# Rescheduling of the normalisation-statistics and low-part work of the three convolutions across PE, ACT, DVE and Pool in the steady-state cycle

A Trainium2 kernel in raw Bass, reviewed for correctness before it was run.

## The reference

~~~python
import numpy as np
import jax
import jax.numpy as jnp
def _softmax(x, axis=-1):
    return jax.nn.softmax(x, axis=axis)
def _gelu(x):
    return jax.nn.gelu(x, approximate=True)
def _silu(x):
    return jax.nn.silu(x)
def _sigmoid(x):
    return jax.nn.sigmoid(x)
def _layernorm(x, axis=-1, eps=1e-05):
    m = jnp.mean(x, axis=axis, keepdims=True)
    v = jnp.var(x, axis=axis, keepdims=True)
    return (x - m) / jnp.sqrt(v + eps)
def _scatter_add(tgt, idx, src, axis=0):
    return tgt.at[idx].add(src)
def _segment_sum(src, seg, n):
    return jax.ops.segment_sum(src, seg, n)
kernel_name = 'mk_conv_preact_d4_conv_nchw16_r4_758e38'
def setup_inputs(seed: int=0):
    np.random.seed(seed)
    _w = jnp.asarray
    def _rec_inputs():
        import jax
        import jax.numpy as jnp
        _gk = jax.random.key(seed)
        x = -7.109e-05 + 0.9999 * jax.random.normal(jax.random.fold_in(_gk, 1), (8, 16, 128, 128), jnp.float32)
        return x
    x = _rec_inputs()
    def _L0_conv_setup():
        import jax, jax.numpy as jnp
        import numpy as np
        B, CIN, COUT, H, W = (16, 16, 16, 128, 128)
        KH, KW = (3, 3)
        STRIDE = 1
        PAD = 1
        key = jax.random.key(seed)
        k1, k2, k3 = jax.random.split(key, 3)
        std_w = 6.0 / (CIN + COUT)
        x = jax.random.normal(k1, (B, CIN, H, W), dtype=jnp.float32)
        weights = jax.random.uniform(k2, (COUT, CIN, KH, KW), dtype=jnp.float32, minval=-std_w, maxval=std_w)
        biases = jax.random.uniform(k3, (COUT,), dtype=jnp.float32, minval=-std_w, maxval=std_w)
        return {'x': x, 'weights': weights, 'biases': biases}
    _L0_conv_all = _L0_conv_setup()
    _L0_conv_in = {k: v for k, v in _L0_conv_all.items() if k in ('weights', 'biases')}
    del _L0_conv_all
    def _L1_conv_setup():
        import jax, jax.numpy as jnp
        import numpy as np
        key = jax.random.key(seed)
        W = jax.random.normal(key, (16, 16, 32, 32), dtype=jnp.float32)
        return {'W': W, 'num_iters': 5}
    _L1_conv_all = _L1_conv_setup()
    _L1_conv_in = {k: v for k, v in _L1_conv_all.items() if k in ()}
    del _L1_conv_all
    def _L2_conv_setup():
        import jax, jax.numpy as jnp
        import numpy as np
        K_SIZE = 3
        PAD = K_SIZE // 2
        def _diag_L(n, k):
            half = k // 2
            d = np.zeros(n, dtype=np.float32)
            d[:half] = 1.0
            d[n - half:] = 1.0
            if 2 * half < k:
                d[half] = 1.0
            return d
        def _circular_pad(w, H, W, k, p):
            w = jnp.roll(jnp.pad(jnp.flip(w, -1), ((0, 0), (0, 0), (0, 0), (0, W - k))), -p, axis=-1)
            w = jnp.roll(jnp.pad(jnp.flip(w, -2), ((0, 0), (0, 0), (0, H - k), (0, 0))), -p, axis=-2)
            return w
        key = jax.random.key(seed)
        kx, kw = jax.random.split(key)
        x = jax.random.normal(kx, (16, 16, 64, 64), dtype=jnp.float32)
        weight = jax.random.normal(kw, (16, 16, 3, 3), dtype=jnp.float32) * (2.0 / (16 * 9)) ** 0.5
        return {'x': x, 'weight': weight}
    _L2_conv_all = _L2_conv_setup()
    _L2_conv_in = {k: v for k, v in _L2_conv_all.items() if k in ('weight',)}
    del _L2_conv_all
    def _L3_conv_setup():
        import jax, jax.numpy as jnp
        import numpy as np
        KERNEL_SIZE = 3
        STRIDE = 1
        PADDING = 1
        key = jax.random.key(seed)
        k1, k2 = jax.random.split(key)
        x = jax.random.normal(k1, (16, 16, 128, 128), dtype=jnp.float32)
        K = jax.random.normal(k2, (3, 3, 16, 16), dtype=jnp.float32)
        return {'x': x, 'K': K}
    _L3_conv_all = _L3_conv_setup()
    _L3_conv_in = {k: v for k, v in _L3_conv_all.items() if k in ('K',)}
    del _L3_conv_all
    return {'x': x, 'L0_conv_weights': _L0_conv_in['weights'], 'L0_conv_biases': _L0_conv_in['biases'], 'L2_conv_weight': _L2_conv_in['weight'], 'L3_conv_K': _L3_conv_in['K']}
def reference(x, L0_conv_weights, L0_conv_biases, L2_conv_weight, L3_conv_K):
    import jax
    import jax.numpy as jnp
    def _L0_conv_ref(x, weights, biases):
        import jax, jax.numpy as jnp
        import numpy as np
        B, CIN, COUT, H, W = (16, 16, 16, 128, 128)
        KH, KW = (3, 3)
        STRIDE = 1
        PAD = 1
        out = jax.lax.conv_general_dilated(x, weights, window_strides=(STRIDE, STRIDE), padding=((PAD, PAD), (PAD, PAD)), dimension_numbers=('NCHW', 'OIHW', 'NCHW'))
        return out + biases[None, :, None, None]
    def _L1_conv_ref(W, num_iters):
        import jax, jax.numpy as jnp
        import numpy as np
        n = W.shape[-1]
        absW = jnp.abs(W)
        norm1 = jnp.max(jnp.sum(absW, axis=-2), axis=-1)
        norminf = jnp.max(jnp.sum(absW, axis=-1), axis=-1)
        scale = (norm1 * norminf)[..., None, None]
        X = jnp.swapaxes(W, -1, -2) / scale
        two_I = 2.0 * jnp.eye(n, dtype=W.dtype)
        for _ in range(num_iters):
            X = jnp.matmul(X, two_I - jnp.matmul(W, X))
        return X
    def _L2_conv_ref(x, weight):
        import jax, jax.numpy as jnp
        import numpy as np
        K_SIZE = 3
        PAD = K_SIZE // 2
        def _diag_L(n, k):
            half = k // 2
            d = np.zeros(n, dtype=np.float32)
            d[:half] = 1.0
            d[n - half:] = 1.0
            if 2 * half < k:
                d[half] = 1.0
            return d
        def _circular_pad(w, H, W, k, p):
            w = jnp.roll(jnp.pad(jnp.flip(w, -1), ((0, 0), (0, 0), (0, 0), (0, W - k))), -p, axis=-1)
            w = jnp.roll(jnp.pad(jnp.flip(w, -2), ((0, 0), (0, 0), (0, H - k), (0, 0))), -p, axis=-2)
            return w
        B, Ci, H, W = x.shape
        k, p = (K_SIZE, PAD)
        w_pad = _circular_pad(weight, H, W, k, p)
        dL = jnp.asarray(np.outer(_diag_L(H, k), _diag_L(W, k)))
        Lw = jnp.fft.fft2(w_pad * dL)
        Kx = jnp.fft.ifft2(x, norm='ortho')
        z = jnp.einsum('oihw,bihw->bohw', Lw, Kx)
        y = jnp.fft.fft2(z, norm='ortho')
        return jnp.real(y).astype(x.dtype)
    def _L3_conv_ref(x, K):
        import jax, jax.numpy as jnp
        import numpy as np
        KERNEL_SIZE = 3
        STRIDE = 1
        PADDING = 1
        k = KERNEL_SIZE
        C = x.shape[1]
        O = K.shape[-1]
        Kw = K.reshape(k * k * C, O).reshape(C, k, k, O)
        Kw = jnp.transpose(Kw, (1, 2, 0, 3))
        y = jax.lax.conv_general_dilated(x, Kw, window_strides=(STRIDE, STRIDE), padding=[(PADDING, PADDING), (PADDING, PADDING)], dimension_numbers=('NCHW', 'HWIO', 'NCHW'))
        P = x.shape[-1] + 2 * PADDING
        n_loop = len(range(0, P - k, STRIDE))
        out_size = (P - k) // STRIDE + 1
        idx = jnp.arange(out_size)
        m = (idx < n_loop).astype(y.dtype)
        y = y * m[:, None] * m[None, :]
        return y
    def _gn(v, G=8, eps=1e-05):
        B_, C_, H_, W_ = v.shape
        g = v.reshape(B_, G, C_ // G, H_, W_)
        m = jnp.mean(g, axis=(2, 3, 4), keepdims=True)
        s = jnp.var(g, axis=(2, 3, 4), keepdims=True)
        return ((g - m) / jnp.sqrt(s + eps)).reshape(v.shape)
    def _ln_c(v, eps=1e-06):
        m = jnp.mean(v, axis=1, keepdims=True)
        s = jnp.var(v, axis=1, keepdims=True)
        return (v - m) / jnp.sqrt(s + eps)
    def _ln_t(v, eps=1e-05):
        m = jnp.mean(v, axis=-1, keepdims=True)
        s = jnp.var(v, axis=-1, keepdims=True)
        return (v - m) / jnp.sqrt(s + eps)
    def _to_tokens(v):
        B_, C_, H_, W_ = v.shape
        return v.reshape(B_, C_, H_ * W_).transpose(0, 2, 1)
    def _from_tokens(t, like):
        B_, C_, H_, W_ = like.shape
        return t.transpose(0, 2, 1).reshape(B_, C_, H_, W_)
    x = x + _L0_conv_ref(_gn(x), L0_conv_weights, L0_conv_biases)
    x = x + _L1_conv_ref(_gn(x), 5)
    x = x + _L2_conv_ref(_gn(x), L2_conv_weight)
    x = x + _L3_conv_ref(_gn(x), L3_conv_K)
    return x
_drawn_inputs = setup_inputs
def setup_inputs(seed=0):
    import zlib
    import numpy as np
    out = dict(_drawn_inputs(seed))
    spreads = {}
    factors = {}
    for name, (base, spread) in spreads.items():
        noise = np.random.default_rng([zlib.crc32(name.encode()), seed]).standard_normal(out[name].shape)
        drawn = base * np.exp(spread * noise) if base else spread * noise
        out[name] = jnp.asarray(drawn.astype(out[name].dtype))
    for name, factor in factors.items():
        out[name] = (out[name] * factor).astype(out[name].dtype)
    return out
~~~

## The kernel before

This version passed the check below.

Parts that the change does not touch are left out, as marked.

~~~python
import concourse.bass as bass
import numpy as np
from concourse import mybir
from contextlib import ExitStack
B, C, H, W = 8, 16, 128, 128
G = 8
GC = C // G
EPS = 1e-5
TAPS = 3
WIN = 8
OUT_ROWS = WIN - TAPS + 1
NBLK = -(-H // OUT_ROWS)
LAST_ROW = H + 1 - WIN
OP = OUT_ROWS * C
FULL = (NBLK - 1) * OUT_ROWS
SPLIT_G = [(0, 4), (4, 4), (8, 4), (12, 4), (16, 4), (20, 2)]
NG = len(SPLIT_G)
WN = TAPS * OP
NMAT = 4
ROUNDS = C // (2 * NMAT)
NCHK = C // NMAT
STEPS = 5
K_IDENT = 0
K_SELM = K_IDENT + 128
K_SELL = K_SELM + 128
K_RES = K_SELL + 128
K_TAP = K_RES + WN
K_HOT = K_TAP + TAPS * OUT_ROWS
K_EDGE = K_HOT + G
K_ALL = K_EDGE + 4
# ... lines 31 to 61 left out
def wait(eng, sem, value):
    if isinstance(value, int) and value <= 0:
        return
    eng.wait_ge(sem, value)
def build(nc, x, w0, b0, w2, w3, consts, y, rows_dram):
    f32, f32r = mybir.dt.float32, mybir.dt.float32r
    ALU, ACT, AX = mybir.AluOpType, mybir.ActivationFunctionType, mybir.AxisListType
    ctx = ExitStack()
    with ctx:
        def sb(name, shape, dt=f32):
            return ctx.enter_context(nc.sbuf_tensor(name, shape, dt))
        def pb(name, shape):
            return ctx.enter_context(nc.psum_tensor(name, shape, f32))
        def sem(name):
            return ctx.enter_context(nc.semaphore(name))
# ... lines 77 to 125 left out
        x1 = sb("x1", [H, C, W])
        x2 = sb("x2", [H, C, W])
        DN = sb("DN", [H, C, W])
        st = sb("st", [128, G, 6])
        dev = sb("dev", [128, 2, G * 2])
        tB = sb("tB", [128, 6, G])
        tC = sb("tC", [128, 6, G])
        pick = sb("pick", [128, 2, G])
        R = [[sb(f"R{s}{j}", [128, NMAT, 128]) for j in range(2)] for s in range(2)]
        V = [sb(f"V{ch}", [128, NMAT, 128]) for ch in range(NCHK)]
        U = [sb(f"U{ch}", [128, NMAT, 128]) for ch in range(NCHK)]
# ... lines 137 to 146 left out
        s_x1 = sem("x1_rows_loaded")
        sB_bn, sB_sum, sB_ve, sB_sd, sB_ready = (sem(f"rows_B_{n}") for n in ("stat", "sum", "var", "sqrt", "ready"))
        sC_bn, sC_sum, sC_ve, sC_sd, sC_ready = (sem(f"rows_C_{n}") for n in ("stat", "sum", "var", "sqrt", "ready"))
        s_chainB = sem("chain_B")
        s_chainC = sem("chain_rows_C")
        s_DN = sem("DN_ready")
        s_T = sem("transposed")
# ... lines 154 to 168 left out
        s_xs = sem("x2_stored")
        s_x2 = sem("x2_ready")
        s_ycol = sem("y_column_ready")
        s_y = sem("y_stored")
# ... lines 173 to 202 left out
        def store_x2(sp, b, ch):
            if ch == 0:
                wait(sp, cC.s_win, at(16 * n_x2, b))
            sp.wait_ge(s_x2, at(NCHK, b, ch + 1))
            cs = slice(NMAT * ch, NMAT * (ch + 1))
            sp.dma_start(rows_dram[1:H + 1, cs, :], x2[:, cs, :]).then_inc(s_xs, 16)
        def store_x2_edges(sp, b):
            sp.wait_ge(s_x2, at(NCHK, b, NCHK))
            sp.dma_start(rows_dram[0:1, :, :], x2[H - 1:H, :, :]).then_inc(s_xs, 16)
            sp.dma_start(rows_dram[H + 1:H + 2, :, :], x2[0:1, :, :]).then_inc(s_xs, 16)
        def load_x2(sp, b, g):
            if g == 0:
# ... lines 215 to 249 left out
        def newton(dve, link, inv, ve, sd, t1, t2):
# ... lines 251 to 254 left out
            link(dve.tensor_tensor(inv, t1, t2, ALU.mult))
        class Chain:
            def __init__(self, eng, s, per, b, done=0):
                self.eng, self.s, self.per, self.b, self.n = eng, s, per, b, done
# ... lines 259 to 265 left out
        NWIN = 1 + 6 + 5 + 2
        def win_stats_1(dve, c, b, *parts):
            n, last = (n_x if c is cA else n_x3), NBLK // 3
            for part in parts:
# ... lines 270 to 273 left out
                if part == 2:
                    link = Chain(dve, c.s_chain, NWIN, b)
                    link(dve.bn_stats(c.bn[:, last, :], c.win[:, NBLK - 1, :]))
                    dve.memset(col(c, SPARE), 0.0)
                    dve.bn_aggr(c.mv[:, 0, :], c.bn[:, 0:last, :])
                    dve.bn_aggr(c.mv[:, 1, :], c.bn[:, last, :]).then_inc(c.s_stat, 1)
        def win_stats_2(dve, c, b):
            link = Chain(dve, c.s_chain, NWIN, b, 1)
            dve.wait_ge(c.s_sum, at(2, b, 1))
            link(dve.tensor_copy(col(c, MEAN), win_ps[:, 0:1]))
# ... lines 284 to 294 left out
            dve.tensor_scalar(c.win[:, NBLK - 1, :], c.win[:, NBLK - 1, :], edge_keep[:, 1:2],
                              col(c, ADD + 1), ALU.mult, ALU.add).then_inc(c.s_fix, 1)
        def win_stats_3(dve, c, b):
            link = Chain(dve, c.s_chain, NWIN, b, 7)
            dve.wait_ge(c.s_sum, at(2, b, 2))
            dve.tensor_scalar(col(c, VE), win_ps[:, 1:2], EPS, None, ALU.add).then_inc(c.s_ve, 1)
            dve.wait_ge(c.s_sd, at(1, b, 1))
            newton(dve, link, col(c, INV), col(c, VE), col(c, SD), col(c, T1), col(c, T2))
        def win_weights(dve, c, b):
            conv_weights(dve, Chain(dve, c.s_chain, NWIN, b, 12), c, b, col(c, INV))
        def conv_weights(dve, link, c, b, inv):
            wait(dve, c.s_acc, at(NG, b))
            link(dve.scalar_tensor_tensor(c.scaled[:, :], c.base[:, :], inv, residual, ALU.mult, ALU.add))
            link(dve.tensor_copy(c.w[:, 0, :], c.scaled[:, :]))
            dve.tensor_tensor(c.w[:, 1, :], c.scaled[:, :], c.w[:, 0, :].bitcast(f32), ALU.subtract)\
                .then_inc(c.s_w, 1)
        def low_parts(dve, c, b, g):
            k0, kn = SPLIT_G[g]
            dve.wait_ge(c.s_dh, at(NG, b, g + 1))
            dve.scalar_tensor_tensor(c.d[:, 1, k0:k0 + kn, 1:W + 1], c.win[:, k0:k0 + kn, :], col(c, MEAN),
                                     c.d[:, 0, k0:k0 + kn, 1:W + 1].bitcast(f32),
                                     ALU.subtract, ALU.subtract).then_inc(c.s_dl, 1)
        def high_parts(act, c, b, g):
            k0, kn = SPLIT_G[g]
            if c is cD:
                if isinstance(b, int) and b + 2 >= B:
                    act.wait_ge(cA.s_acc, at(NG, B))
                else:
# ... lines 323 to 332 left out
        def win_mean(pe, c, b):
            pe.wait_ge(c.s_stat, at(2, b, 1))
            pe.matmul(win_ps[:, 0:1], sel_main, c.mv[:, 0, 0:1], start=True, stop=False)
            pe.matmul(win_ps[:, 0:1], sel_last, c.mv[:, 1, 0:1], start=False, stop=True).then_inc(c.s_sum, 1)
        def win_var(pe, c, b):
            pe.wait_ge(c.s_stat, at(2, b, 2))
            pe.matmul(win_ps[:, 1:2], sel_main, col(c, DEV), start=True, stop=False)
            pe.matmul(win_ps[:, 1:2], sel_last, col(c, DEV + 1), start=False, stop=True).then_inc(c.s_sum, 1)
        NROW = 4 + 5
        def row_stats_1(dve, rows, s_bn, half):
            for g in range(half * G // 2, (half + 1) * G // 2):
                ins = dve.bn_stats(st[:, g, :], rows[:, GC * g:GC * (g + 1), :])
            if half == 1:
                ins.then_inc(s_bn, 1)
        def row_stats_2(dve, link, s_bn, s_sum, t, b):
            mean = t[:, 0, :]
            halves = st[:, :, :].rearrange("p g (a t) -> p (g a) t", t=3)
# ... lines 350 to 357 left out
            dve.tensor_tensor(sq, sq, halves[:, :, 2], ALU.add).then_inc(s_bn, 1)
        def row_stats_3(dve, link, s_sum, s_ve, t, b):
            dve.wait_ge(s_sum, at(2, b, 2))
            link(dve.tensor_reduce(t[:, 4, :], row_ps[:, 2 * G:4 * G].rearrange("p (g a) -> p g a", a=2),
# ... lines 362 to 375 left out
        def conv_group(pe, c, b, g, prev, beside=False):
# ... lines 377 to 380 left out
            if c is cC:
                pe.wait_ge(s_pad, at(NG, b, g + 1))
            if beside and g < 2:
                pe.wait_ge(s_V0, at(NCHK, b + 1, 2 + g + 1))
            elif g >= 2:
# ... lines 386 to 407 left out
            wn = W - 1 if c is cD else W
            act.activation(c.out[:, k0:k0 + kn, 0:wn], conv_ps[g % 2][0:OP, 0:kn, 0:wn], ACT.Identity,
                           bias=col(c, OUTB, rows=OP)).then_inc(c.s_out, 1)
        def copy_column(pool, out, in_):
            p, *n = out.shape
            ones = ones_all[0:p, 0:int(np.prod(n))]
            if len(n) == 3:
                ones = ones.rearrange("p (a k o) -> p a k o", a=n[0], o=1)
            else:
                ones = ones.unsqueeze(2)
            return pool.tensor_tensor(out, in_, ones, ALU.mult)
        def y_column(pool, i):
            pool.wait_ge(cC.s_out, at(NG, i, NG))
            wait(pool, s_y, at(16 * n_y, i))
            copy_column(pool, cD.out[:, :, W - 1:W], cC.out[:, :, W - 1:W]).then_inc(s_ycol, 1)
        per_R = NCHK * (STEPS - 1)
        per_V = NCHK * (STEPS - 1)
        per_Vp = NCHK * STEPS
        T_ps = [V_ps[0], V_ps[1], conv_ps[0], conv_ps[1]]
        def n_R(r, k, s):
            return 2 * (STEPS - 1) * r + 2 * k + s + 1
        def n_Vp(r, k, s):
            return 2 * STEPS * r + 2 * k + s + 1
        def sp_cycle(sp, i, prev, nxt, nxt2):
            if prev:
                windows_from_windows(sp, i - 1)
            store_x2(sp, i, 0)
            store_x2(sp, i, 1)
            if nxt:
                for g in range(NG):
                    rows_from_windows(sp, i + 1, g)
            store_x2(sp, i, 2)
            store_x2(sp, i, 3)
            store_x2_edges(sp, i)
            for g in range(NG):
                load_x2(sp, i, g)
            if prev:
                store_y(sp, i - 1)
        def pe_gram(pe, b, ch):
            s = ch % 2
            if ch >= 2:
                pe.wait_ge(s_R, at(per_R, b, n_R(0, STEPS - 2, s)))
            for m in range(NMAT):
                ins = pe.matmul(R_ps[s][:, m, :], DN[:, NMAT * ch + m, :], DN[:, NMAT * ch + m, :],
                                start=True, stop=True)
            ins.then_inc(s_Gr, 1)
        def pe_norms(pe, b, prev, nxt):
            wait(pe, s_x2, at(NCHK, b))
            for ch in range(NCHK):
                pe.wait_ge(s_DN, at(NCHK, b, ch + 1))
                if ch >= 2:
                    if isinstance(b, int) and b < 2:
                        pe.wait_ge(cA.s_out, at(NG, b, NG + ch - 3))
                    else:
                        pe.wait_ge(cD.s_out, at(NG, b - 2, NG + ch - 3))
                for m in range(NMAT):
                    ins = pe.transpose(T_ps[ch][:, m, :], DN[:, NMAT * ch + m, :], ident)
                ins.then_inc(s_T, 1)
            pe_gram(pe, b, 0)
            pe_gram(pe, b, 1)
            if nxt:
                win_mean(pe, cA, b + 1)
            for g in range(NG):
                if nxt and g == 2:
                    win_var(pe, cA, b + 1)
                if prev:
                    conv_group(pe, cC, b - 1, g, None, True)
                if g == 2:
                    pe.wait_ge(s_abs, at(1, b, 1))
                    pe.transpose(row_ps[0:2 * C, 128:256], sums[:, :, :].rearrange("p a c -> p (a c)"), ident)\
                        .then_inc(s_nT, 1)
                if g == 3:
                    pe.wait_ge(s_dg, at(1, b, 1))
                    pe.matmul(row_ps[:, 256:256 + 2 * C], ones_all[0:2 * C, :], diag[:, :],
                              start=True, stop=True).then_inc(s_nB, 1)
        def pe_step(pe, b, r, k):
            for s in range(2):
                ch = 2 * r + s
                Rk = R[s][(k + r) % 2]
                if k == 0:
                    pe.wait_ge(s_R0, at(NCHK, b, ch + 1))
                    pe.wait_ge(s_V0, at(NCHK, b, ch + 1))
                    if r > 0:
                        pe.wait_ge(s_x2, at(NCHK, b, ch - 1))
                else:
                    pe.wait_ge(s_R, at(per_R, b, n_R(r, k - 1, s)))
                if k < STEPS - 1:
                    for m in range(NMAT):
                        ins = pe.matmul(R_ps[s][:, m, :], Rk[:, m, :], Rk[:, m, :], start=True, stop=True)
                    ins.then_inc(s_Rp, 1)
                elif r + 1 < ROUNDS:
                    pe_gram(pe, b, ch + 2)
                if k > 0:
                    pe.wait_ge(s_V, at(per_V, b, n_R(r, k - 1, s)))
                for m in range(NMAT):
                    ins = pe.matmul(V_ps[s][:, m, :], Rk[:, m, :], V[ch][:, m, :], start=True, stop=True)
                ins.then_inc(s_Vp, 1)
        def pe_cycle(pe, i, prev, nxt, nxt2):
            pe_norms(pe, i, prev, nxt)
            for k in range(STEPS):
                pe_step(pe, i, 0, k)
            if nxt and not prev:
                pe.wait_ge(s_V0, at(NCHK, i, NCHK))
            for g in range(NG):
                if nxt:
                    conv_group(pe, cA, i + 1, g, (cC, i - 1) if prev else None)
                if prev and g == 2:
                    win_mean(pe, cD, i - 1)
                if prev and g == 5:
                    win_var(pe, cD, i - 1)
            for k in range(STEPS):
                pe_step(pe, i, 1, k)
                if nxt and k == 3:
                    row_mean(pe, sB_bn, sB_sum, i + 1)
            if nxt:
                row_var(pe, sB_bn, sB_sum, i + 1)
            for g in range(NG):
                if prev:
                    conv_group(pe, cD, i - 1, g, (cA, i + 1) if nxt else (cC, i - 1))
                if g == 2:
                    row_mean(pe, sC_bn, sC_sum, i)
                if g == 4:
                    row_var(pe, sC_bn, sC_sum, i)
        def pe_end(pe):
            i = B - 1
            for g in range(NG):
                conv_group(pe, cC, i, g, (cD, i - 1))
            win_mean(pe, cD, i)
            win_var(pe, cD, i)
            for g in range(NG):
                conv_group(pe, cD, i, g, (cC, i))
        def act_sqrt(act, s_ve, s_sd, out, in_, b):
            act.wait_ge(s_ve, at(1, b, 1))
            act.activation(out, in_, ACT.Sqrt).then_inc(s_sd, 1)
        def act_norms(act, b, prev, nxt):
            for ch in range(NCHK):
                act.wait_ge(s_T, at(NCHK, b, ch + 1))
                act.activation(V[ch][:, :, :], T_ps[ch][:, :, :], ACT.Copy).then_inc(s_V0, 1)
            for g in range(NG):
                if prev and g < 2:
                    high_parts(act, cC, b - 1, 2 + 2 * g)
                    high_parts(act, cC, b - 1, 3 + 2 * g)
                if prev:
                    conv_out(act, cC, b - 1, g)
                if nxt and g == 1:
                    win_sqrt(act, cA, b + 1)
                if nxt and 1 <= g < 5:
                    high_parts(act, cA, b + 1, g - 1)
        def act_step(act, b, r, k, s):
            act.wait_ge(s_Rp, at(per_R, b, n_R(r, k, s)))
            if k > 0:
                act.wait_ge(s_Vp, at(per_Vp, b, n_Vp(r, k - 1, s)))
            act.activation(R[s][(k + 1 + r) % 2][:, :, :], R_ps[s][:, :, :], ACT.Copy).then_inc(s_R, 1)
        def win_sqrt(act, c, b):
            act_sqrt(act, c.s_ve, c.s_sd, col(c, SD), col(c, VE), b)
        def keep_x1(act, b):
            wait(act, s_xs, at(16 * n_xs, b))
            c1 = NMAT * NCHK // 2
            act.activation(x2[:, c1:C, :], x1[:, c1:C, :], ACT.Copy).then_inc(s_keep, 1)
        def act_cycle(act, i, prev, nxt, nxt2):
            act_norms(act, i, prev, nxt)
            for k in range(STEPS - 1):
                act_step(act, i, 0, k, 0)
                act_step(act, i, 0, k, 1)
                if nxt and k < 2:
                    high_parts(act, cA, i + 1, 4 + k)
                if k == 2:
                    keep_x1(act, i)
            if nxt:
                for g in range(NG):
                    conv_out(act, cA, i + 1, g)
            for k in range(STEPS - 1):
                act_step(act, i, 1, k, 0)
                act_step(act, i, 1, k, 1)
                if prev:
                    if k == 0:
                        win_sqrt(act, cD, i - 1)
                    if k >= 1:
                        high_parts(act, cD, i - 1, 2 * k - 2)
                        high_parts(act, cD, i - 1, 2 * k - 1)
            for g in range(NG):
                if prev:
                    conv_out(act, cD, i - 1, g)
                if nxt and g == 0:
                    act_sqrt(act, sB_ve, sB_sd, tB[:, 3, :], tB[:, 2, :], i + 1)
                if g == 4:
                    act_sqrt(act, sC_ve, sC_sd, tC[:, 3, :], tC[:, 2, :], i)
            high_parts(act, cC, i, 0)
            high_parts(act, cC, i, 1)
        def act_end(act):
            i = B - 1
            for g in range(2, NG):
                high_parts(act, cC, i, g)
            for g in range(NG):
                conv_out(act, cC, i, g)
            win_sqrt(act, cD, i)
            for g in range(NG):
                high_parts(act, cD, i, g)
            for g in range(NG):
                conv_out(act, cD, i, g)
        NROW_B = NROW + 1
        perB = NROW_B + 6
        perRC = NROW + 7
        def dve_norms(dve, b, prev, nxt):
            link = Chain(dve, s_chainB, perB, b, NROW_B)
            for ch in range(NCHK):
                dve.wait_ge(s_DN, at(NCHK, b, ch + 1))
                dve.tensor_reduce(sums[:, 0, NMAT * ch:NMAT * (ch + 1)], DN[:, NMAT * ch:NMAT * (ch + 1), :],
                                  AX.X, ALU.add, apply_absolute_value=True)
            if prev:
                low_parts(dve, cC, b - 1, 2)
                low_parts(dve, cC, b - 1, 3)
            for ch in range(NCHK):
                dve.wait_ge(s_V0, at(NCHK, b, ch + 1))
                ins = dve.tensor_reduce(sums[:, 1, NMAT * ch:NMAT * (ch + 1)], V[ch][:, :, :],
                                        AX.X, ALU.add, apply_absolute_value=True)
            ins.then_inc(s_abs, 1)
            if nxt:
                win_stats_2(dve, cA, b + 1)
            if prev:
                low_parts(dve, cC, b - 1, 4)
                low_parts(dve, cC, b - 1, 5)
            if nxt:
                win_stats_3(dve, cA, b + 1)
            dve.wait_ge(s_nT, at(1, b, 1))
            link(dve.tensor_reduce(top[:, :], row_ps[0:2 * C, 128:256], AX.X, ALU.max))
            dve.tensor_scalar(diag[:, :], ident[0:2 * C, 0:2 * C], top[:, :], None, ALU.mult)\
                .then_inc(s_dg, 1)
            if nxt:
                win_weights(dve, cA, b + 1)
            dve.wait_ge(s_nB, at(1, b, 1))
            link(dve.tensor_copy(norms[:, :, :].rearrange("p a c -> p (a c)"), row_ps[:, 256:256 + 2 * C]))
            link(dve.tensor_tensor(scl[:, 0, :], norms[:, 0, :], norms[:, 1, :], ALU.mult))
            link(dve.reciprocal(scl[:, 1, :], scl[:, 0, :]))
            link(dve.tensor_scalar(scl[:, 2, :], scl[:, 1, :], -1.0, None, ALU.mult))
            link(dve.tensor_tensor(scl[:, 3, :].rearrange("p (g a) -> p g a", a=GC),
                                   scl[:, 1, :].rearrange("p (g a) -> p g a", a=GC),
                                   tB[:, 4, :].unsqueeze(2).broadcast_to([128, G, GC]), ALU.mult))
        def dve_R0(dve, b, ch):
            s = ch % 2
            dve.wait_ge(s_Gr, at(NCHK, b, ch + 1))
            if ch >= 2:
                dve.wait_ge(s_Vp, at(per_Vp, b, n_Vp(0, STEPS - 2, s)))
            for m in range(NMAT):
                ins = dve.scalar_tensor_tensor(R[s][ch // 2][:, m, :], R_ps[s][:, m, :],
                                               scl[:, 2, NMAT * ch + m:NMAT * ch + m + 1], ident,
                                               ALU.mult, ALU.add)
            ins.then_inc(s_R0, 1)
        def dve_step(dve, b, r, k, s):
            ch = 2 * r + s
            dve.wait_ge(s_Vp, at(per_Vp, b, n_Vp(r, k, s)))
            if k == 0:
                dve.wait_ge(s_V0s, at(NCHK, b, ch + 1))
                for m in range(NMAT):
                    ins = dve.scalar_tensor_tensor(V[ch][:, m, :], V_ps[s][:, m, :],
                                                   scl[:, 3, NMAT * ch + m:NMAT * ch + m + 1],
                                                   U[ch][:, m, :], ALU.mult, ALU.add)
                ins.then_inc(s_V, 1)
            elif k < STEPS - 1:
                dve.wait_ge(s_V, at(per_V, b, n_R(r, k - 1, s)))
                dve.tensor_tensor(V[ch][:, :, :], V_ps[s][:, :, :], V[ch][:, :, :], ALU.add).then_inc(s_V, 1)
            else:
                dve.wait_ge(s_U, at(NCHK, b, ch + 1))
                if ch == 0:
                    wait(dve, s_xs, at(16 * n_xs, b))
                dve.tensor_tensor(x2[:, NMAT * ch:NMAT * (ch + 1), :], V_ps[s][:, :, :],
                                  U[ch][:, :, :], ALU.add).then_inc(s_x2, 1)
        def dve_rows_C_mean(dve, link, b):
            row_stats_2(dve, link, sC_bn, sC_sum, tC, b)
            link(dve.tensor_tensor(pick[:, 0, :], tC[:, 0, :], onehot, ALU.mult))
            link(dve.tensor_reduce(col(cC, MEAN), pick[:, 0, :], AX.X, ALU.add))
            dve.tensor_scalar(col(cC, NEG), col(cC, MEAN), -1.0, None, ALU.mult).then_inc(cC.s_fix, 1)
            link(dve.tensor_copy(col(cC, OUTB), col(cC, MEAN)))
        def dve_rows_C_weights(dve, link, b):
            row_stats_4(dve, link, sC_sd, tC, b)
            link(dve.tensor_tensor(pick[:, 1, :], tC[:, 1, :], onehot, ALU.mult))
            link(dve.tensor_reduce(col(cC, INV), pick[:, 1, :], AX.X, ALU.add))
            conv_weights(dve, link, cC, b, col(cC, INV))
            assert link.n == perRC, link.n
        def dve_rows_B_end(dve, link, b):
            row_stats_4(dve, link, sB_sd, tB, b)
            link(dve.tensor_tensor(tB[:, 4, :], tB[:, 2, :], tB[:, 1, :], ALU.mult))
            assert link.n == NROW_B, link.n
        def dve_cycle(dve, i, prev, nxt, nxt2):
            dve_norms(dve, i, prev, nxt)
            dve_R0(dve, i, 0)
            dve_R0(dve, i, 1)
            if nxt:
                low_parts(dve, cA, i + 1, 0)
                low_parts(dve, cA, i + 1, 1)
            for k in range(STEPS - 1):
                for s in range(2):
                    dve_step(dve, i, 0, k, s)
                    if nxt and k in (1, 2):
                        low_parts(dve, cA, i + 1, 2 * k + s)
                    if prev and k == 3:
                        win_stats_1(dve, cD, i - 1, s)
            dve_step(dve, i, 0, STEPS - 1, 0)
            dve_step(dve, i, 0, STEPS - 1, 1)
            if prev:
                win_stats_1(dve, cD, i - 1, 2)
            dve_R0(dve, i, 2)
            dve_R0(dve, i, 3)
            if prev:
                win_stats_2(dve, cD, i - 1)
            for k in range(STEPS):
                for s in range(2):
                    dve_step(dve, i, 1, k, s)
                    if prev and (k, s) == (0, 1):
                        win_stats_3(dve, cD, i - 1)
                    if prev and (k, s) == (1, 0):
                        win_weights(dve, cD, i - 1)
                    if nxt and (k, s) == (1, 1):
                        dve.wait_ge(s_x1, at(16 * n_x1, i + 1, 16 * n_x1))
                        row_stats_1(dve, x1, sB_bn, 0)
                    if nxt and (k, s) == (2, 0):
                        row_stats_1(dve, x1, sB_bn, 1)
                    if prev and (k, s) == (2, 1):
                        low_parts(dve, cD, i - 1, 0)
                    if nxt and (k, s) == (3, 1):
                        link = Chain(dve, s_chainB, perB, i + 1)
                        row_stats_2(dve, link, sB_bn, sB_sum, tB, i + 1)
                    if prev and (k, s) == (3, 1):
                        for g in range(1, NG):
                            low_parts(dve, cD, i - 1, g)
            if nxt:
                row_stats_3(dve, link, sB_sum, sB_ve, tB, i + 1)
            if nxt2:
                win_stats_1(dve, cA, i + 2, 0)
            if nxt:
                dve_rows_B_end(dve, link, i + 1)
            dve.wait_ge(s_x2, at(NCHK, i, NCHK))
            row_stats_1(dve, x2, sC_bn, 0)
            row_stats_1(dve, x2, sC_bn, 1)
            link = Chain(dve, s_chainC, perRC, i)
            if nxt2:
                win_stats_1(dve, cA, i + 2, 1)
            dve_rows_C_mean(dve, link, i)
            if nxt2:
                win_stats_1(dve, cA, i + 2, 2)
            row_stats_3(dve, link, sC_sum, sC_ve, tC, i)
            dve_rows_C_weights(dve, link, i)
            low_parts(dve, cC, i, 0)
            low_parts(dve, cC, i, 1)
        def dve_end(dve):
            for g in range(2, NG):
                low_parts(dve, cC, B - 1, g)
            win_stats_1(dve, cD, B - 1, 0, 1, 2)
            win_stats_2(dve, cD, B - 1)
            win_stats_3(dve, cD, B - 1)
            win_weights(dve, cD, B - 1)
            for g in range(NG):
                low_parts(dve, cD, B - 1, g)
        def pool_DN(pool, b):
            pool.wait_ge(sB_bn, at(2, b, 2))
            wait(pool, s_Gr, at(NCHK, b))
            for ch in range(NCHK):
                gs = slice(ch * NMAT // GC, (ch + 1) * NMAT // GC)
                pool.tensor_tensor(
                    DN[:, NMAT * ch:NMAT * (ch + 1), :].rearrange("p (g a) w -> p g (a w)", a=GC),
                    x1[:, NMAT * ch:NMAT * (ch + 1), :].rearrange("p (g a) w -> p g (a w)", a=GC),
                    tB[:, 0, gs].unsqueeze(2).broadcast_to([128, NMAT // GC, GC * W]),
                    ALU.subtract).then_inc(s_DN, 1)
        def pool_pads(pool, b, *groups):
            for g in groups:
                k0, kn = SPLIT_G[g]
                pool.wait_ge(cC.s_dl, at(NG, b, g + 1))
                d = cC.d[:, :, k0:k0 + kn, :]
                copy_column(pool, d[:, :, :, 0:1], d[:, :, :, W:W + 1].bitcast(f32))
                copy_column(pool, d[:, :, :, W + 1:W + 2], d[:, :, :, 1:2].bitcast(f32)).then_inc(s_pad, 1)
        def pool_add(pool, b, ch):
            pool.wait_ge(s_V, at(per_V, b, n_R(ch // 2, STEPS - 2, ch % 2)))
            if ch == 2:
                pool.wait_ge(s_keep, at(1, b, 1))
            kept = x1 if ch < 2 else x2
            pool.tensor_tensor(U[ch][:, :, :], V[ch][:, :, :], kept[:, NMAT * ch:NMAT * (ch + 1), :],
                               ALU.add).then_inc(s_U, 1)
        def pool_cycle(pool, i, prev, nxt, nxt2):
            if prev:
                pool_pads(pool, i - 1, 2, 3, 4, 5)
            for ch in range(NCHK):
                pool.wait_ge(s_R0, at(NCHK, i, 1))
                pool.tensor_tensor(U[ch][:, :, :], V[ch][:, :, :],
                                   scl[:, 3, NMAT * ch:NMAT * (ch + 1)].unsqueeze(2)
                                   .broadcast_to([128, NMAT, 128]), ALU.mult).then_inc(s_V0s, 1)
            if prev:
                y_column(pool, i - 1)
            if nxt2:
                for g in range(2):
                    load_x(pool, i + 2, g)
            pool_add(pool, i, 0)
            pool_add(pool, i, 1)
            if nxt2:
                for g in range(2, NG):
                    load_x(pool, i + 2, g)
            if nxt:
                pool_DN(pool, i + 1)
            pool_add(pool, i, 2)
            pool_add(pool, i, 3)
            pool_pads(pool, i, 0, 1)
        n_wld = 3 * WIN + OUT_ROWS
        def cycles(eng, cycle):
            cycle(eng, 0, False, True, True)
            cycle(eng, 1, True, True, True)
            with eng.Fori(2, B - 2) as i:
                cycle(eng, i, True, True, True)
            cycle(eng, B - 2, True, True, False)
            cycle(eng, B - 1, True, False, False)
        @block.sync
        def _(sp):
            sp.dma_start(cst[:, :], consts).then_inc(s_cst, 16)
            for j in range(OUT_ROWS):
                sp.dma_start(bias[j * C:(j + 1) * C, :], b0.rearrange("(c a) -> c a", a=1)).then_inc(s_wld, 16)
            for c in (cA, cC, cD):
                for j in range(WIN):
                    sp.dma_start(c.compact[j * C:(j + 1) * C, :, :, :], c.weights).then_inc(s_wld, 16)
            for g in range(NG):
                rows_from_windows(sp, 0, g)
            cycles(sp, sp_cycle)
            windows_from_windows(sp, B - 1)
            store_y(sp, B - 1)
            sp.wait_ge(s_y, 16 * n_y * B)
            sp.wait_ge(s_yrow, 16 * B)
        @block.gpsimd
        def _(pool):
            pool.wait_ge(s_zero, 1)
            for g in range(NG):
                load_x(pool, 0, g)
            pool.memset(ones_mean[:, :], 1.0 / (GC * W)).then_inc(s_init, 1)
            pool.memset(ones_var[:, :], 1.0 / (GC * H * W)).then_inc(s_init, 1)
            pool.memset(ones_all[:, :], 1.0).then_inc(s_init, 1)
            pool.memset(cA.d[:, :, :, 0:1].bitcast(f32), 0.0).then_inc(s_init, 1)
            pool.memset(cA.d[:, :, :, W + 1:W + 2].bitcast(f32), 0.0).then_inc(s_init, 1)
            for g in range(NG):
                load_x(pool, 1, g)
            pool_DN(pool, 0)
            cycles(pool, pool_cycle)
            pool_pads(pool, B - 1, 2, 3, 4, 5)
            y_column(pool, B - 1)
        @block.scalar
        def _(act):
            win_sqrt(act, cA, 0)
            for g in range(NG):
                high_parts(act, cA, 0, g)
            for g in range(NG):
                conv_out(act, cA, 0, g)
            act_sqrt(act, sB_ve, sB_sd, tB[:, 3, :], tB[:, 2, :], 0)
            cycles(act, act_cycle)
            act_end(act)
        @block.vector
        def _(dve):
            for c in (cA, cD):
                dve.memset(c.win[:, 0, :], 0.0)
                ins = dve.memset(c.win[:, NBLK - 1, :], 0.0)
                if c is cA:
                    ins.then_inc(s_zero, 1)
                else:
                    ins.then_inc(s_zero, 1)
            dve.wait_ge(s_cst, 16)
            dve.wait_ge(s_wld, 16 * n_wld)
            n = 0
            for c in (cA, cC, cD):
                base = c.base[:, :].rearrange("p (x r c) -> p x r c", x=TAPS, r=OUT_ROWS)
                tmp = c.scaled[:, :].rearrange("p (x r c) -> p x r c", x=TAPS, r=OUT_ROWS)
                for dy in range(TAPS):
# ... lines 873 to 879 left out
                    if dy:
                        dve.tensor_tensor(base, base, tmp, ALU.add).then_inc(s_toep, 1)
                        n += 1
                        dve.wait_ge(s_toep, n)
            win_stats_1(dve, cA, 0, 0, 1, 2)
            win_stats_2(dve, cA, 0)
            win_stats_3(dve, cA, 0)
            win_weights(dve, cA, 0)
            for g in range(NG):
                low_parts(dve, cA, 0, g)
            dve.wait_ge(s_x1, 16 * n_x1)
            row_stats_1(dve, x1, sB_bn, 0)
            row_stats_1(dve, x1, sB_bn, 1)
            link = Chain(dve, s_chainB, perB, 0)
            row_stats_2(dve, link, sB_bn, sB_sum, tB, 0)
            row_stats_3(dve, link, sB_sum, sB_ve, tB, 0)
            dve_rows_B_end(dve, link, 0)
            win_stats_1(dve, cA, 1, 0, 1, 2)
            cycles(dve, dve_cycle)
            dve_end(dve)
        @block.tensor
        def _(pe):
            pe.wait_ge(s_cst, 16)
            pe.wait_ge(s_init, 5)
            win_mean(pe, cA, 0)
            win_var(pe, cA, 0)
            for g in range(NG):
                conv_group(pe, cA, 0, g, None)
            row_mean(pe, sB_bn, sB_sum, 0)
            row_var(pe, sB_bn, sB_sum, 0)
            cycles(pe, pe_cycle)
            pe_end(pe)
def kernel(x, L0_conv_weights, L0_conv_biases, L2_conv_weight, L3_conv_K):
# ... lines 913 to 925 left out
    args = [nc.dram_tensor(n, a.shape, mybir.dt.from_np(a.dtype), kind="ExternalInput").ap()
            for n, a in arrays.items()]
    y = nc.dram_tensor("y", (B, C, H, W), mybir.dt.float32, kind="ExternalOutput").ap()
    rows_dram = nc.dram_tensor("rows_dram", (H + 2, C, W), mybir.dt.float32, kind="Internal").ap()
# ... lines 930 to 933 left out
~~~

## The change

The change spreads Vector-engine work more evenly over the per-image cycle. The variance, square root and weight scaling of the next image's first convolution move out of the norm phase into the first Newton round. The row statistics of `x2` start as soon as `x2` is complete, ahead of the last `cD` low parts and the end of the rows-B chain. PE, ACT and Pool are reordered to match: `win_var` follows `pe_norms`, `row_mean`/`row_var` for rows C sit one conv group later, and `pool_DN` follows the last two `pool_add` calls.

~~~diff
--- before.py
+++ after.py
@@ -467,10 +467,8 @@
             pe_gram(pe, b, 1)
             if nxt:
                 win_mean(pe, cA, b + 1)
             for g in range(NG):
-                if nxt and g == 2:
-                    win_var(pe, cA, b + 1)
                 if prev:
                     conv_group(pe, cC, b - 1, g, None, True)
                 if g == 2:
                     pe.wait_ge(s_abs, at(1, b, 1))
@@ -503,8 +501,10 @@
                     ins = pe.matmul(V_ps[s][:, m, :], Rk[:, m, :], V[ch][:, m, :], start=True, stop=True)
                 ins.then_inc(s_Vp, 1)
         def pe_cycle(pe, i, prev, nxt, nxt2):
             pe_norms(pe, i, prev, nxt)
+            if nxt:
+                win_var(pe, cA, i + 1)
             for k in range(STEPS):
                 pe_step(pe, i, 0, k)
             if nxt and not prev:
                 pe.wait_ge(s_V0, at(NCHK, i, NCHK))
@@ -523,11 +523,11 @@
                 row_var(pe, sB_bn, sB_sum, i + 1)
             for g in range(NG):
                 if prev:
                     conv_group(pe, cD, i - 1, g, (cA, i + 1) if nxt else (cC, i - 1))
-                if g == 2:
+                if g == 3:
                     row_mean(pe, sC_bn, sC_sum, i)
-                if g == 4:
+                if g == 5:
                     row_var(pe, sC_bn, sC_sum, i)
         def pe_end(pe):
             i = B - 1
             for g in range(NG):
@@ -548,12 +548,10 @@
                     high_parts(act, cC, b - 1, 2 + 2 * g)
                     high_parts(act, cC, b - 1, 3 + 2 * g)
                 if prev:
                     conv_out(act, cC, b - 1, g)
-                if nxt and g == 1:
-                    win_sqrt(act, cA, b + 1)
-                if nxt and 1 <= g < 5:
-                    high_parts(act, cA, b + 1, g - 1)
+                if nxt and g >= 3:
+                    high_parts(act, cA, b + 1, g - 3)
         def act_step(act, b, r, k, s):
             act.wait_ge(s_Rp, at(per_R, b, n_R(r, k, s)))
             if k > 0:
                 act.wait_ge(s_Vp, at(per_Vp, b, n_Vp(r, k - 1, s)))
@@ -568,10 +566,14 @@
             act_norms(act, i, prev, nxt)
             for k in range(STEPS - 1):
                 act_step(act, i, 0, k, 0)
                 act_step(act, i, 0, k, 1)
-                if nxt and k < 2:
-                    high_parts(act, cA, i + 1, 4 + k)
+                if nxt and k == 0:
+                    win_sqrt(act, cA, i + 1)
+                    high_parts(act, cA, i + 1, 3)
+                if nxt and k == 1:
+                    high_parts(act, cA, i + 1, 4)
+                    high_parts(act, cA, i + 1, 5)
                 if k == 2:
                     keep_x1(act, i)
             if nxt:
                 for g in range(NG):
@@ -621,21 +623,17 @@
                 dve.wait_ge(s_V0, at(NCHK, b, ch + 1))
                 ins = dve.tensor_reduce(sums[:, 1, NMAT * ch:NMAT * (ch + 1)], V[ch][:, :, :],
                                         AX.X, ALU.add, apply_absolute_value=True)
             ins.then_inc(s_abs, 1)
-            if nxt:
-                win_stats_2(dve, cA, b + 1)
             if prev:
                 low_parts(dve, cC, b - 1, 4)
                 low_parts(dve, cC, b - 1, 5)
             if nxt:
-                win_stats_3(dve, cA, b + 1)
+                win_stats_2(dve, cA, b + 1)
             dve.wait_ge(s_nT, at(1, b, 1))
             link(dve.tensor_reduce(top[:, :], row_ps[0:2 * C, 128:256], AX.X, ALU.max))
             dve.tensor_scalar(diag[:, :], ident[0:2 * C, 0:2 * C], top[:, :], None, ALU.mult)\
                 .then_inc(s_dg, 1)
-            if nxt:
-                win_weights(dve, cA, b + 1)
             dve.wait_ge(s_nB, at(1, b, 1))
             link(dve.tensor_copy(norms[:, :, :].rearrange("p a c -> p (a c)"), row_ps[:, 256:256 + 2 * C]))
             link(dve.tensor_tensor(scl[:, 0, :], norms[:, 0, :], norms[:, 1, :], ALU.mult))
             link(dve.reciprocal(scl[:, 1, :], scl[:, 0, :]))
@@ -694,19 +692,21 @@
             dve_R0(dve, i, 1)
             if nxt:
                 low_parts(dve, cA, i + 1, 0)
                 low_parts(dve, cA, i + 1, 1)
-            for k in range(STEPS - 1):
+            for k in range(STEPS):
                 for s in range(2):
                     dve_step(dve, i, 0, k, s)
-                    if nxt and k in (1, 2):
-                        low_parts(dve, cA, i + 1, 2 * k + s)
-                    if prev and k == 3:
-                        win_stats_1(dve, cD, i - 1, s)
-            dve_step(dve, i, 0, STEPS - 1, 0)
-            dve_step(dve, i, 0, STEPS - 1, 1)
+                    if nxt and (k, s) == (0, 1):
+                        win_stats_3(dve, cA, i + 1)
+                    if nxt and (k, s) == (1, 0):
+                        win_weights(dve, cA, i + 1)
+                    if nxt and (1, 1) <= (k, s) <= (3, 0):
+                        low_parts(dve, cA, i + 1, 2 * k + s - 1)
+                    if prev and (k, s) == (3, 1):
+                        win_stats_1(dve, cD, i - 1, 0)
             if prev:
-                win_stats_1(dve, cD, i - 1, 2)
+                win_stats_1(dve, cD, i - 1, 1, 2)
             dve_R0(dve, i, 2)
             dve_R0(dve, i, 3)
             if prev:
                 win_stats_2(dve, cD, i - 1)
@@ -724,32 +724,36 @@
                         row_stats_1(dve, x1, sB_bn, 1)
                     if prev and (k, s) == (2, 1):
                         low_parts(dve, cD, i - 1, 0)
                     if nxt and (k, s) == (3, 1):
-                        link = Chain(dve, s_chainB, perB, i + 1)
-                        row_stats_2(dve, link, sB_bn, sB_sum, tB, i + 1)
+                        link_B = Chain(dve, s_chainB, perB, i + 1)
+                        row_stats_2(dve, link_B, sB_bn, sB_sum, tB, i + 1)
                     if prev and (k, s) == (3, 1):
-                        for g in range(1, NG):
-                            low_parts(dve, cD, i - 1, g)
+                        low_parts(dve, cD, i - 1, 1)
+                    if prev and (k, s) == (4, 0):
+                        low_parts(dve, cD, i - 1, 2)
+            dve.wait_ge(s_x2, at(NCHK, i, NCHK))
+            row_stats_1(dve, x2, sC_bn, 0)
+            row_stats_1(dve, x2, sC_bn, 1)
+            if prev:
+                for g in range(3, NG):
+                    low_parts(dve, cD, i - 1, g)
             if nxt:
-                row_stats_3(dve, link, sB_sum, sB_ve, tB, i + 1)
+                row_stats_3(dve, link_B, sB_sum, sB_ve, tB, i + 1)
+            link = Chain(dve, s_chainC, perRC, i)
+            dve_rows_C_mean(dve, link, i)
             if nxt2:
                 win_stats_1(dve, cA, i + 2, 0)
             if nxt:
-                dve_rows_B_end(dve, link, i + 1)
-            dve.wait_ge(s_x2, at(NCHK, i, NCHK))
-            row_stats_1(dve, x2, sC_bn, 0)
-            row_stats_1(dve, x2, sC_bn, 1)
-            link = Chain(dve, s_chainC, perRC, i)
+                dve_rows_B_end(dve, link_B, i + 1)
+            row_stats_3(dve, link, sC_sum, sC_ve, tC, i)
             if nxt2:
                 win_stats_1(dve, cA, i + 2, 1)
-            dve_rows_C_mean(dve, link, i)
-            if nxt2:
-                win_stats_1(dve, cA, i + 2, 2)
-            row_stats_3(dve, link, sC_sum, sC_ve, tC, i)
             dve_rows_C_weights(dve, link, i)
             low_parts(dve, cC, i, 0)
             low_parts(dve, cC, i, 1)
+            if nxt2:
+                win_stats_1(dve, cA, i + 2, 2)
         def dve_end(dve):
             for g in range(2, NG):
                 low_parts(dve, cC, B - 1, g)
             win_stats_1(dve, cD, B - 1, 0, 1, 2)
@@ -799,12 +803,12 @@
             pool_add(pool, i, 1)
             if nxt2:
                 for g in range(2, NG):
                     load_x(pool, i + 2, g)
+            pool_add(pool, i, 2)
+            pool_add(pool, i, 3)
             if nxt:
                 pool_DN(pool, i + 1)
-            pool_add(pool, i, 2)
-            pool_add(pool, i, 3)
             pool_pads(pool, i, 0, 1)
         n_wld = 3 * WIN + OUT_ROWS
         def cycles(eng, cycle):
             cycle(eng, 0, False, True, True)
~~~

## The check

The check is the build for the chip, then a run in the instruction-level simulator with its race detector on. The run must end, and the outputs must be finite and agree with the reference within bounds. The ways it can end:

A. it passes
B. a data race: two accesses to the same memory (SBUF, PSUM or DRAM) that nothing orders, a PSUM bank conflict among them
C. a semaphore race: a wait that different increments can meet, or an increment or clear that is not ordered with a wait and can change what the wait sees
D. deadlock or hang: instructions wait on each other for ever, whether the build finds the cycle, the simulator stops, or the run times out
E. NaN or inf turns up in an output or on the way
F. wrong values: finite, but they differ from the reference by more than the check allows
G. a read of memory that was never written or still holds another tile's data, or an access out of bounds
H. the build refuses the kernel: no space, an operand or instruction that the hardware rules do not allow, or a check of the builder such as low-precision accumulation
I. the chip stops the program with an error

## The review, before the run

Helpers in the omitted lines are read from their signatures and call sites.

**`row_ps`, rows B against rows C (least trusted).** Rows B and rows C share this PSUM tensor. The mean uses columns `0:2*G` and the variance `2*G:4*G`. That is columns 0–31 on all 128 partitions, inside one 2 KiB bank.
- Before, DVE ran `row_stats_3` for B, which reads `row_ps[:, 2*G:4*G]`, and only then `row_stats_1(dve, x2, sC_bn, 1)`. The increment of `sC_bn` that releases PE's `row_mean(pe, sC_bn, sC_sum, i)` therefore followed the read.
- Now `sC_bn` is incremented first and the B read comes later. Nothing in `sC_bn` covers that read any more.
- With `prev` true another path closes it. `row_mean` sits after `conv_group(cD, i-1, 3)`, which must wait for `conv_out(cD, 1)` to free `conv_ps[1]`. On ACT that follows `act_sqrt(act, sB_ve, ...)` at `g == 0`, and `sB_ve` follows the linked read. Moving from `g == 2` to `g == 3` makes this work, because group 2 needs only `conv_out(cD, 0)`, issued before the sqrt.
- Cycle 0 is `cycle(eng, 0, False, True, True)`. `prev` is false, so PE issues no cD group and goes from `row_var(..., i + 1)` straight to `row_mean` for C. DVE has no cD low parts and goes from the last `bn_stats` of `x2` straight to `row_stats_3` for B of image 1.
- Both are released at about the same moment: `sB_sum` was satisfied during the last Newton step, and `sC_bn` has just fired. PE writes columns 0–15 while DVE reads columns 16–31 of the same bank and partitions, with no semaphore between them.
- The Trainium skill's PSUM page says such an overlap collides even when the columns are disjoint. Cycle `B-1` has no B rows and is safe.

**`st`.** `row_stats_1` on `x2` overwrites what `row_stats_2` for B read. `dve.wait_ge(s_x2, at(NCHK, i, NCHK))` waits on DVE instructions issued after that read, so it is safe. PE's B mean was consumed through `sB_sum`.

**`dev`.** `row_stats_2` for C writes it after `row_stats_3` for B has waited for `row_var`. Safe.

**Chains.** `link_B` uses `s_chainB` and `link` uses `s_chainC`, so interleaving them mixes no counts. Norms still make 6 links after `NROW_B` = 10. The `cA` chain stays 1+6+5+2 = 14, in the same order.

**`win_ps`.** PE's `win_var(cA)` follows `win_stats_2` through `s_stat`. `win_mean(cD)` waits for `cD.s_stat`, incremented after DVE has read cA's variance. Safe.

**Group coverage.** `2 * k + s - 1` over (1,1), (2,0), (2,1), (3,0) gives 2, 3, 4, 5, with 0 and 1 done before. ACT makes 0–2 in norms, 3 at k=0, and 4 and 5 at k=1. For cD, low parts are 0, 1, 2, then 3–5. Each group appears once.

**Deadlock.**
- `win_stats_3` at (0,1) needs PE's `win_var`, issued before `pe_step`, and ACT's sqrt after its k=0 steps. Both are reachable.
- ACT's sqrt for C at `g == 4` needs `row_var` at `g == 5`. That needs conv group 5, which needs only `conv_out` 3.
- `pool_add` 2 and 3 now precede `pool_DN` and need DVE's k=3 steps and, for `pool_add` 2, `s_keep` from ACT's `keep_x1`, which ACT issues at k=2 of the first Newton round.
- `load_x` groups 2–5 follow `pool_add` 0 and 1, by which time low parts 2–5 are issued.

No cycle found.

**`DN`, `x1`, `tB`.** `pool_DN` still waits for `sB_bn` and `s_Gr`. The rows-B end writes no part of `tB[:, 0, :]`, which Pool may still be reading.

**Numerics, shapes, memory.** The formulas, operands and allocations are unchanged, and every read keeps its producer.

The doubt that remains is whether the detector treats disjoint columns of one bank as a conflict. The earlier schedule kept every PE write and DVE read of `row_ps` ordered.

A 0.27, B 0.61, C 0.02, D 0.05, E 0.01, F 0.02, G 0.01, H 0.005, I 0.005

Forecast: B

## The result

The version failed with a data race.

~~~text
PsumBankConflict: PSUM bank conflict (core 0): PE WRITE(row_ps) and the earlier DVE READ(row_ps) both use PSUM bank 7, partitions 0-31, and nothing orders them: the earlier instruction is DVE instruction #193 and engine PE is only synchronized with DVE instructions through #192. Two engines may not access one 2048-byte PSUM bank within the same 32-partition quadrant at the same time, reads included and whether or not their bytes overlap (here partitions 0-127 on DVE and 0-127 on PE): the bank is one single-ported RAM per partition and the hardware does not arbitrate. On trn2 the NEFF runs to completion and NRT reports TRAINIUM_NC_ERROR_TYPE_PSUM_COLLISION (NRT_EXEC_COMPLETED_WITH_ERR, code 1004), a colliding read can return corrupted data and a colliding Activation or DVE write is mostly dropped; measured for every pairing of a PE write, an Activation read or write and a DVE read or write in one block, clean across quadrants and across banks. Order the two with a semaphore wait, or put them on different banks. (neuron-cc's scheduler fences such pairs, in a pass concourse does not run; Tile serializes the accesses to each PSUM bank.)
Prior Instruction I-2319 : DVE TensorReduce wait:S[rows_B_sum]>=4 out=[dt.float32@tB_set+32:[[48, 128], [1, 8]]] in=[dt.float32@row_ps_set+16:[[512, 128], [2, 8], [1, 2]]] op=AluOpType.add axis=AxisListType.X  update:S[chain_B]++1
Current Instruction I-4358 :  PE Matmult wait:S[rows_C_stat]>=1 out=[dt.float32@row_ps_set:[[512, 128], [1, 16]]] in=[dt.float32@st_set+1:[[48, 128], [3, 16]], dt.float32@ones_mean_set:[[128, 128], [1, 128]]] start_tensor_calc=True stop_tensor_calc=True tile_size=(128, 128) tile_position=(0, 0)  update:S[rows_C_sum]++1
~~~

## The repair

A later version passed the same check. Against the failing version:

~~~diff
--- before.py
+++ after.py
@@ -727,24 +727,24 @@
                     if nxt and (k, s) == (3, 1):
                         link_B = Chain(dve, s_chainB, perB, i + 1)
                         row_stats_2(dve, link_B, sB_bn, sB_sum, tB, i + 1)
                     if prev and (k, s) == (3, 1):
                         low_parts(dve, cD, i - 1, 1)
                     if prev and (k, s) == (4, 0):
                         low_parts(dve, cD, i - 1, 2)
             dve.wait_ge(s_x2, at(NCHK, i, NCHK))
             row_stats_1(dve, x2, sC_bn, 0)
+            if nxt:
+                row_stats_3(dve, link_B, sB_sum, sB_ve, tB, i + 1)
             row_stats_1(dve, x2, sC_bn, 1)
             if prev:
                 for g in range(3, NG):
                     low_parts(dve, cD, i - 1, g)
-            if nxt:
-                row_stats_3(dve, link_B, sB_sum, sB_ve, tB, i + 1)
             link = Chain(dve, s_chainC, perRC, i)
             dve_rows_C_mean(dve, link, i)
             if nxt2:
                 win_stats_1(dve, cA, i + 2, 0)
             if nxt:
                 dve_rows_B_end(dve, link_B, i + 1)
             row_stats_3(dve, link, sC_sum, sC_ve, tC, i)
             if nxt2:
                 win_stats_1(dve, cA, i + 2, 1)
~~~

## Which parts matter

Each of these was run through the same check:

- only the part of the repair at lines 736 to 736 (from `row_stats_1(dve, x2, sC_bn, 1)`) of the failing version: was refused by the build ("AssertionError: 11 /   line 904, in _: cycles(dve, dve_cycle) /   line 816, in cycles: cycle(eng, 0, False, True, True)")
- only the part of the repair at lines 740 to 741 (from `if nxt:`) of the failing version: was refused by the build ("AssertionError: 9 /   line 900, in _: cycles(dve, dve_cycle) /   line 812, in cycles: cycle(eng, 0, False, True, True)")

## Why

**The fault.** `row_ps` holds the row statistics of two separate jobs in one PSUM bank: rows B of image `i + 1` and rows C of image `i`. After the change, DVE runs these lines in this order:

`row_stats_1(dve, x2, sC_bn, 0)`
`row_stats_1(dve, x2, sC_bn, 1)`
`row_stats_3(dve, link_B, sB_sum, sB_ve, tB, i + 1)`

The second line ends in `ins.then_inc(s_bn, 1)`, which releases PE's `row_mean(pe, sC_bn, sC_sum, i)`. The third line reads `row_ps[:, 2 * G:4 * G]`. The release is therefore given before the read, and it cannot vouch for the read.

**The trip.** The two waits in the message fix it.
- The DVE read waits for `rows_B_sum` at 4. That is `at(2, b, 2)` with b = 1: image 1, handled in cycle 0.
- The PE matmul waits for `rows_C_stat` at 1. That is the first increment of image 0, also in cycle 0.

The operands agree. DVE reads 16 values from element 16, and PE writes 16 values from element 0. The columns are disjoint, but the bank is the same on all 128 partitions.

**Why nothing else orders them.** Cycle 0 is `cycle(eng, 0, False, True, True)`, so `prev` is false.
- PE skips every `conv_group` of `cD`. It goes from `row_var(pe, sB_bn, sB_sum, i + 1)` to `row_mean` for C with one wait, on `sC_bn`. Moving `row_mean` from `g == 2` to `g == 3` adds no wait here.
- DVE skips the `cD` low parts, so the B read is the next DVE instruction after the releasing `bn_stats`.

This fits the message: PE is synchronised through #192 and the read is #193. That #192 is the last `bn_stats` follows from the code order; the tool does not name it.

Before the change, `row_stats_3` for B stood ahead of both `row_stats_1` calls on `x2`. The same increment then came after the read.

**The repair.** It is one move. `row_stats_3` for B goes between the two halves of `row_stats_1` on `x2`, and its old call is deleted. Of the two halves, the second is the one that increments `sC_bn`, so `row_mean` for C is again released after the B read. This is a real ordering, not a silenced check.

The two single-part runs do not split the cure.
- The insertion alone leaves two calls, and the build refuses it with `AssertionError: 11`.
- The deletion alone leaves none, and the build refuses it with `AssertionError: 9`.

These numbers are one above and one below `NROW_B` = 10, which fits `assert link.n == NROW_B, link.n` and one link per call. Both halves are needed to keep the chain count, and neither part reached the simulator.

**What has nothing to do with it.** The repair keeps the rest of the change and passes: the move of `win_var`, the new places of `cA`'s statistics and low parts, the `pool_DN` order, and the later `row_mean` and `row_var` slots.

**Not settled.** The report names one conflict, in cycle 0. Whether the failing version was also unordered in later cycles was not run. There PE first passes `conv_group` 3 of `cD`. The review's argument from that runs through ACT's `conv_out` and square root, and it depends partly on lines that are left out. The repair gives the order in every cycle whatever the answer.

## On a chip

The fault can do harm on a chip: the Trainium skill's PSUM page says that a TensorE write and a VectorE access to one bank and quadrant collide even at disjoint columns, that the run then ends with status 1004, and that a colliding read mostly returns wrong data. Here that read feeds the variance of image 1's row groups. The two accesses must overlap in time for this, and no run shown tells how often they would.

## The review in hindsight

The review was right in letter, place and trip. The deciding step was to ask what `sC_bn` still guarantees once the B read moves behind its increment: "Nothing in `sC_bn` covers that read any more."

It then did not stop at the steady-state cycle, where another path seemed to give an order. It tried `cycle(eng, 0, False, True, True)`, where that path does not exist. The columns it gave, 0–15 for the PE write and 16–31 for the DVE read, are those of the tool's message.

Its argument that cycles with `prev` true are closed was not tested by any run above. It had said at the start that omitted helpers were read from their call sites.

## What to carry to other kernels

When an instruction that increments a semaphore is moved ahead of other work on its engine, list the accesses that used to stand before the increment and now stand after it; that semaphore no longer orders the waiter behind them. For PSUM make the list by bank and 32-partition quadrant, because a read of other columns in the same bank and quadrant can still collide. Repeat the check for the first and last trips, where skipped branches can remove the waits that order the steady state.
